# A change to a kernel

A Trainium2 kernel in raw Bass. Each change is traced through the code before it is run; then its result is given, and at the end why.

## The inputs

The reference program's inputs, by name, type and shape:

~~~text
x: float32 [8, 512, 512]
ctx_1024: float32 [8, 77, 512]
L0_xattn_Wq: float32 [512, 512]
L0_xattn_bq: float32 [512]
L0_xattn_Wk: float32 [512, 512]
L0_xattn_bk: float32 [512]
L0_xattn_Wv: float32 [512, 512]
L0_xattn_bv: float32 [512]
L0_xattn_Wo: float32 [512, 512]
L0_xattn_bo: float32 [512]
L0_ffn_ln1_weight: float32 [512]
L0_ffn_ln1_bias: float32 [512]
L0_ffn_ln2_weight: float32 [512]
L0_ffn_ln2_bias: float32 [512]
L0_ffn_qkv_weight: float32 [768, 512]
L0_ffn_proj_weight: float32 [512, 512]
L0_ffn_router_weight: float32 [512, 8]
L0_ffn_moe_w1: float32 [8, 512, 1024]
L0_ffn_moe_w2: float32 [8, 1024, 512]
~~~

## The kernel

This version passes the check below. Parts that the changes do not touch are left out, as marked.

~~~python
from contextlib import ExitStack
import concourse.bass as bass
from concourse import mybir
F32 = mybir.dt.float32
F32R = mybir.dt.float32r
I32 = mybir.dt.int32
ALU = mybir.AluOpType
ACT = mybir.ActivationFunctionType
X = mybir.AxisListType.X
P = 128
S = 8
L = 512
D = 512
KT = D // P
H = 16
DH = D // H
SK = 77
NKV = 4
HQ = H // NKV
QKV = D + 2 * NKV * DH
NC = L // P
NT = S * NC
N = S * L
E = 8
F = 1024
FT = F // P
CAP = 1280
BPE = CAP // P
NBLK = E * BPE
GB = 2
GPE = BPE // GB
NG = E * GPE
EPS = 1e-5
SCALE = float(DH) ** -0.5
MASKED = -1e30
HUGE = -3e38
class At:
    def __init__(self, c, off, period=8):
        self.c, self.off, self.period = c, off, period
        self.s = off % period
        self.chunk = c + off // period
    def count(self, k, i=0):
        if isinstance(self.c, int):
            return k * (self.period * self.c + self.off) + i
        return self.c * (k * self.period) + (k * self.off + i)
    def turns(self, ring, k=16, i=0):
        return (self.c * (k * (self.period // ring))) + (k * (self.off // ring) + i)
    def within(self, n):
        return not isinstance(self.c, int) or 0 <= self.period * self.c + self.off < n
def need(engine, sem, value):
    if not isinstance(value, int) or value > 0:
        engine.wait_ge(sem, value)
def need_apart(engine, *waits):
    waits = [(sem, v if isinstance(v, int) else engine.to_reg(v)) for sem, v in waits]
    if not all(isinstance(v, int) for _, v in waits):
        engine.wait_ge(waits[0][0], 1)
    for sem, v in waits:
        need(engine, sem, v)
def bc(ap, axis, shape):
    return ap.unsqueeze(axis).to_broadcast(shape)
def build(nc, a, out):
    x2d = a["x"].rearrange("b l d -> (b l) d")
    out2d = out.rearrange("b l d -> (b l) d")
    z2d = nc.dram_tensor("normed_tokens", [N, D], F32, kind="Internal").ap()
    whole = ExitStack()
    with whole:
        def sem(name):
            return whole.enter_context(nc.semaphore(name))
        def keeper(stack):
            def sb(name, shape, dt=F32):
                return stack.enter_context(nc.sbuf_tensor(name, shape, dt))
            return sb
        sb = keeper(whole)
# ... lines 74 to 80 left out
        tables = {"rows": sb("rows", [P, NBLK], I32), "shares": sb("shares", [P, NBLK])}
# ... lines 82 to 88 left out
JOBS = [("pt", 3, 0), ("pt", 3, 1), ("xt", 1, 0), ("at", 7, 0), ("pt", 3, 2), ("pt", 3, 3), ("q", 2, 0), ("q", 2, 1),
        ("z2t", 8, 0), ("zt", 4, 0), ("pj", 7, 0), ("pv", 3, 0), ("lg", 8, 0), ("qkv", 4, 0), ("qkv", 4, 1),
        ("wo", 3, 0)]
RING = 4
PASSES = ((0, 0), (0, 1), (1, 0))
def job_places():
    places, order = {}, []
    for s in range(8):
        for job in JOBS:
            if job[0] == "q" and s % 2:
                continue
            places[s, job[0], job[2]] = len(order)
            order.append((s, job))
    assert len(order) % RING == 0
    return places, order
def build_main(nc, a, x2d, out2d, z2d, ident, logits, ln2w, ln2b, sb, sem):
# ... lines 105 to 118 left out
    with ExitStack() as st:
        def tmp(name, shape, dt=F32):
            return st.enter_context(nc.sbuf_tensor(name, shape, dt))
# ... lines 122 to 130 left out
        ps = st.enter_context(nc.psum_tensor("setup_ps", [P, 8, 512], F32))
# ... lines 132 to 139 left out
        HC = S * SK // 2
        SMALL = 9
        block = st.enter_context(nc.Block())
        @block.sync
        def _(sp):
            sp.dma_start(cx[:, :, :], a["ctx_1024"].rearrange("b s d -> s b d")).then_inc(ctx_in, 16)
            sp.dma_start(rk[:, :, :], a["L0_xattn_Wk"].rearrange("(k p) n -> p k n", p=P)).then_inc(wk_in, 16)
            sp.dma_start(rv[:, :, :], a["L0_xattn_Wv"].rearrange("(k p) n -> p k n", p=P)).then_inc(wv_in, 16)
            by_group = a["L0_ffn_qkv_weight"].rearrange("(g r) h -> r g h", g=NKV)
            sp.dma_start(rqkv[:, 0:4, :], by_group[0:P, :, :]).then_inc(qkv_in, 16)
            for g in range(NKV):
                rows = slice(g * DH, (g + 1) * DH)
                sp.dma_start(rqkv[rows, 4, :], by_group[P:P + DH, g, :]).then_inc(qkv_in, 16)
                sp.dma_start(rqkv[rows, 5, :], by_group[P + DH:P + 2 * DH, g, :]).then_inc(qkv_in, 16)
            sp.dma_start(rpj[:, :, :], a["L0_ffn_proj_weight"].rearrange("(m p) h -> p m h", p=P)).then_inc(pj_in, 16)
            sp.dma_start(rq[:, :, :], a["L0_xattn_Wq"].rearrange("(k p) n -> p k n", p=P)).then_inc(wq_in, 16)
            sp.dma_start(ro[:, :, :], a["L0_xattn_Wo"].rearrange("(k p) n -> p k n", p=P)).then_inc(wo_in, 16)
        @block.gpsimd
        def _(pool):
            pool.memset(ident[:, :], 0.0).then_inc(made, 1)
            pool.memset(mask[:, :, :], 0.0).then_inc(made, 1)
            pool.memset(expo[:, :], -0.5).then_inc(made, 1)
            pool.wait_ge(made, 3)
            pool.affine_select(out=ident[:, :], in_=ident[:, :], compare_op=ALU.not_equal, fill=1.0, base=0,
                               pattern=[[-1, P]], channel_multiplier=1).then_inc(made, 1)
            pool.affine_select(out=mask[:, 0, :], in_=mask[:, 0, :], compare_op=ALU.is_ge, fill=MASKED, base=0,
                               pattern=[[-1, SK]], channel_multiplier=1).then_inc(made, 1)
            for n, (raw_w, halves, _) in enumerate(plain):
                pool.wait_ge(split_hi, n + 1)
                pool.tensor_tensor(halves[1][:, :, :], raw_w[:, :, :], halves[0][:, :, :].bitcast(F32), ALU.subtract)
        @block.scalar
        def _(act):
            with nc.allow_non_contiguous_dma(reason="512 words of a bias as columns"):
                for dst, name in ((bq, "L0_xattn_bq"), (bk, "L0_xattn_bk"), (ln1w, "L0_ffn_ln1_weight"),
                                  (ln1b, "L0_ffn_ln1_bias"), (ln2w, "L0_ffn_ln2_weight"),
                                  (ln2b, "L0_ffn_ln2_bias")):
                    act.dma_start(dst[:, :], a[name].rearrange("(k p) -> p k", p=P)).then_inc(small_in, 16)
            act.dma_start(bv[:, :], a["L0_xattn_bv"].partition_broadcast(SK)).then_inc(small_in, 16)
            act.dma_start(bo[:, :], a["L0_xattn_bo"].partition_broadcast(P)).then_inc(small_in, 16)
            act.dma_start(wr[:, :, :], a["L0_ffn_router_weight"].rearrange("(k p) e -> p k e", p=P))\
               .then_inc(small_in, 16)
            for raw_w, halves, arrived in plain:
                act.wait_ge(arrived, 16)
                act.activation(halves[0][:, :, :], raw_w[:, :, :], ACT.Copy).then_inc(split_hi, 1)
            for n, (kind, i, h) in enumerate(jobs):
                if kind in ("qkv", "pj"):
                    act.wait_ge(mm_done, n + 1)
                    w, c0, c1 = (wpj, 0, D) if kind == "pj" else (wqkv, 512 * h, 512 if h == 0 else QKV)
                    act.activation(w[0][:, i, c0:c1], ps[:, n % 8, 0:c1 - c0], ACT.Copy).then_inc(hi_done, 1)
        @block.vector
        def _(dve):
            halves = 0
            for n, (kind, i, h) in enumerate(jobs):
                dve.wait_ge(mm_done, n + 1)
                if kind == "ctx":
                    dve.tensor_copy(cT[:, :, i * SK:(i + 1) * SK],
                                    ps[:, n % 8, 0:KT * SK].rearrange("p (k s) -> p k s", k=KT)).then_inc(evac, 1)
                elif kind == "k":
                    dve.wait_ge(small_in, 16 * SMALL)
                    dve.tensor_scalar(kT[:, i, h * HC:(h + 1) * HC], ps[:, n % 8, 0:HC], bk[:, i:i + 1], None,
                                      ALU.add).then_inc(evac, 1)
                elif kind == "v":
                    dve.tensor_tensor(va[:, i, :, :], ps[0:SK, n % 8, :].rearrange("p (h d) -> p h d", h=H),
                                      bv[:, :].rearrange("p (h d) -> p h d", h=H), ALU.add).then_inc(evac, 1)
                else:
                    halves += 1
                    dve.wait_ge(hi_done, halves)
                    w, c0, c1 = (wpj, 0, D) if kind == "pj" else (wqkv, 512 * h, 512 if h == 0 else QKV)
                    dve.tensor_tensor(w[1][:, i, c0:c1], ps[:, n % 8, 0:c1 - c0],
                                      w[0][:, i, c0:c1].bitcast(F32), ALU.subtract).then_inc(evac, 1)
        @block.tensor
        def _(pe):
            pe.wait_ge(made, 5)
            for n, (kind, i, h) in enumerate(jobs):
                need(pe, evac, n - 7)
                bank = ps[:, n % 8, :]
                if kind == "ctx":
                    if n == 0:
                        pe.wait_ge(ctx_in, 16)
                    for k in range(KT):
                        last = pe.transpose(bank[:, k * SK:(k + 1) * SK], cx[:, i, k * P:(k + 1) * P],
                                            ident[0:SK, 0:SK])
                elif kind == "k":
                    pe.wait_ge(wk_in, 16)
                    pe.wait_ge(evac, S)
                    for k in range(KT):
                        last = pe.matmul(bank[:, 0:HC], rk[:, k, i * P:(i + 1) * P],
                                         cT[:, k, h * HC:(h + 1) * HC], start=k == 0, stop=k == KT - 1)
                elif kind == "v":
                    pe.wait_ge(wv_in, 16)
                    for k in range(KT):
                        last = pe.matmul(bank[0:SK, :], cT[:, k, i * SK:(i + 1) * SK], rv[:, k, :],
                                         start=k == 0, stop=k == KT - 1)
                else:
                    if kind == "qkv":
                        pe.wait_ge(qkv_in, 16 * 9)
                        raw, m0, m1 = rqkv, 4 * h, 4 if h == 0 else 6
                    else:
                        pe.wait_ge(pj_in, 16)
                        raw, m0, m1 = rpj, 0, KT
                    for m in range(m0, m1):
                        last = pe.transpose(bank[:, (m - m0) * P:(m - m0 + 1) * P],
                                            raw[:, m, i * P:(i + 1) * P], ident[:, :])
                last.then_inc(mm_done, 1)
    xa = sb("xa", [P, 2, D])
    xc = sb("xc", [P, 2, D])
    xT = [sb("xT_hi", [P, KT, 2 * P], F32R), sb("xT_lo", [P, KT, 2 * P], F32R)]
# ... lines 247 to 276 left out
    with main_psum:
        psS = main_psum.enter_context(nc.psum_tensor("score_ps", [P, 4, 512], F32))
        psR = main_psum.enter_context(nc.psum_tensor("ring_ps", [P, RING, 512], F32))
# ... lines 280 to 297 left out
        def bank(step, kind, i=0):
            return psR[:, places[step % 8, kind, i] % RING, :]
# ... lines 300 to 315 left out
        def pipeline(engine, step):
            for i in range(8):
                step(0, i)
            with engine.Fori(1, NC) as c:
                for i in range(8):
                    step(c, i)
            for i in range(8):
                step(NC, i)
        def row0(t):
            return t.chunk * P + t.s * L
        def split_matmuls(pe, dst, lhs, rhs):
            for k in range(KT):
                for n, (l, r) in enumerate(PASSES):
                    last = pe.matmul(dst, lhs(l, k), rhs(r, k), start=k == 0 and n == 0,
                                     stop=k == KT - 1 and n == 2)
            return last
        block = main_psum.enter_context(nc.Block())
        @block.sync
        def _(sp):
            def step(c, i):
                t = At(c, i)
                if t.within(NT):
                    need(sp, s["xt_mm"], t.count(1, -1))
                    sp.dma_start(xa[:, t.s % 2, :], x2d[bass.ds(row0(t), P), :]).then_inc(xa_in[t.s % 2], 16)
                t = At(c, i - 2)
                if t.within(NT):
                    need(sp, s["x2_done"], t.count(1, -1))
                    sp.dma_start(xc[:, t.s % 2, :], x2d[bass.ds(row0(t), P), :]).then_inc(xc_in[t.s % 2], 16)
            pipeline(sp, step)
        @block.gpsimd
        def _(pool):
            def rstd(dst, var, work, chain, count):
                pool.tensor_scalar(work, var, EPS, None, ALU.add).then_inc(chain, 1)
                need(pool, chain, count)
                return pool.tensor_tensor(dst, work, expo[:, 0:1], ALU.pow)
            def key_products(t, first, last):
                n = t.s + 1
                shape = [P, n, HQ, DH]
                if first == 0:
                    need(pool, s["qkv_evac"], t.count(2, 2))
                for g in range(first, last):
                    need(pool, s["sums_k"], t.count(NKV, g - 1))
                    pool.tensor_tensor(prod_k[:, g % 2, 0:n * P].rearrange("p (t h d) -> p t h d", t=n, h=HQ),
                                       bc(qb[:, t.s % 2, g * P:(g + 1) * P].rearrange("p (h d) -> p h d", h=HQ),
                                          1, shape),
                                       bc(kc[:, 0:n, g * DH:(g + 1) * DH], 2, shape), ALU.mult)\
                        .then_inc(s["prods_k"], 1)
            def value_products(t, first, last):
                n = t.s + 1
                shape = [P, n, HQ, DH]
                if first == 0:
                    pool.wait_ge(s["v_kept"], t.count(1, 1))
                    need(pool, s["sm_p"], t.count(1, 1))
                for g in range(first, last):
                    need(pool, s["sums_v"], t.count(NKV, g - 1))
                    w = pa[:, t.s % 2, g * HQ:(g + 1) * HQ, 0:n].rearrange("p h t -> p t h")
                    pool.tensor_tensor(prod_v[:, g % 2, 0:n * P].rearrange("p (t h d) -> p t h d", t=n, h=HQ),
                                       bc(w, 3, shape), bc(vc[:, 0:n, g * DH:(g + 1) * DH], 2, shape), ALU.mult)\
                        .then_inc(s["prods_v"], 1)
            def step(c, i):
                tq, tv = At(c, i - 5), At(c, i - 6)
                if tq.within(NT):
                    key_products(tq, 0, 1)
                t = At(c, i - 4)
                if t.within(NT):
                    need_apart(pool, (s["stat_c"], t.count(1, 1)))
                    var = mvc[:, t.s, 1:2]
                    pool.tensor_scalar(wc[:, 0:1], var, 1.0 + EPS, EPS * EPS, ALU.mult, ALU.add)\
                        .then_inc(s["pool_c"], 1)
                    need(pool, s["pool_c"], t.count(4, 1))
                    pool.tensor_tensor(rcc[:, t.s % 2:t.s % 2 + 1], wc[:, 0:1], expo[:, 0:1], ALU.pow)\
                        .then_inc(s["rstd_c"], 1)
                    need_apart(pool, (s["rstd_c"], t.count(1, 1)))
                    rstd(rc[:, t.s:t.s + 1], var, wc[:, 1:2], s["pool_c"], t.count(4, 2)).then_inc(s["pool_c"], 1)
                    need_apart(pool, (s["pool_c"], t.count(4, 3)))
                    pool.tensor_scalar(shift_c[:, t.s:t.s + 1], mvc[:, t.s, 0:1], rc[:, t.s:t.s + 1], -1.0, ALU.mult,
                                       ALU.mult).then_inc(s["pool_c"], 1)
                if tq.within(NT):
                    key_products(tq, 1, 2)
                t = At(c, i)
                if t.within(NT):
                    need_apart(pool, (s["stat_x"], t.count(1, 1)))
                    rstd(rx[:, i % 2:i % 2 + 1], mvx[:, i % 2, 1:2], wx[:, :], s["pool_x"], t.count(1, 1))\
                        .then_inc(s["rstd_x"], 1)
                if tq.within(NT):
                    key_products(tq, 2, 3)
                t = At(c, i - 4)
                if t.within(NT):
                    need(pool, s["z_hi"], t.count(1, 1))
                    need(pool, s["qkv_mm"], t.count(2))
                    pool.tensor_tensor(zT[1][:, :, :], y[:, :, :], zT[0][:, :, :].bitcast(F32), ALU.subtract)\
                        .then_inc(s["z_lo"], 1)
                if tq.within(NT):
                    key_products(tq, 3, 4)
                if tv.within(NT):
                    value_products(tv, 0, 1)
                t = At(c, i - 7)
                if t.within(NT):
                    need_apart(pool, (s["stat_f"], t.count(1, 1)))
                    rstd(rf[:, t.s % 2:t.s % 2 + 1], mvf[:, t.s % 2, 1:2], wf[:, :], s["pool_f"], t.count(1, 1))\
                        .then_inc(s["rstd_f"], 1)
                if tv.within(NT):
                    value_products(tv, 1, 2)
                t = At(c, i - 3)
                if t.within(NT):
                    pool.wait_ge(xc_in[t.s % 2], t.turns(2, 16, 16))
                    pool.tensor_tensor(xc[:, t.s % 2, :], xc[:, t.s % 2, :], bo[:, :], ALU.add)\
                        .then_inc(s["bias_x"], 1)
                if tv.within(NT):
                    value_products(tv, 2, 4)
                t = At(c, i - 7)
                if t.within(NT):
                    pool.tensor_tensor(x2[:, t.s, :], x2[:, t.s, :], h1[:, :], ALU.add)\
                        .then_inc(s["base_done"], 1)
            pipeline(pool, step)
        @block.scalar
        def _(act):
            def transposed_shares(t, i, banks):
                for j in banks:
                    act.wait_ge(s["pt_mm"], t.count(4, j + 1))
                    need(act, s["pv_mm"], t.count(1))
                    act.activation(pT[:, j, :, :], bank(i, "pt", j)[0:SK, :].rearrange("p (g n) -> p g n", g=4),
                                   ACT.Copy).then_inc(s["pt_evac"], 1)
            def step(c, i):
                t = At(c, i - 3)
# ... lines 441 to 475 left out
                if t.within(NT):
# ... lines 477 to 482 left out
                    need(act, s["qkv_mm"], t.count(2))
                    act.activation(zT[0][:, :, :], y[:, :, :], ACT.Copy).then_inc(s["z_hi"], 1)
                t = At(c, i - 8)
                if t.within(NT):
                    need(act, s["base_done"], t.count(1, 1))
                    need(act, s["z2_done"], t.count(1, 1))
                    act.dma_start(out2d[bass.ds(row0(t), P), :], x2[:, t.s, :]).then_inc(base_out, 16)
                    act.dma_start(z2d[bass.ds(row0(t), P), :], z2[:, :]).then_inc(z2_out, 16)
                    act.wait_ge(s["z2t_mm"], t.count(1, 1))
                    for k in range(KT):
# ... lines 493 to 517 left out
                if t.within(NT):
                    act.wait_ge(s["lg_mm"], t.count(1, 1))
                    act.activation(logits[:, bass.ds(t.s * NC + t.chunk, 1), :],
                                   bank(i, "lg")[:, 0:E].unsqueeze(1), ACT.Copy).then_inc(s["lg_evac"], 1)
                t = At(c, i - 4)
                if t.within(NT):
                    act.wait_ge(s["qkv_mm"], t.count(2, 1))
                    need(act, s["prods_k"], t.count(NKV, -NKV))
                    act.activation(qb[:, t.s % 2, :], bank(i, "qkv", 0), ACT.Copy).then_inc(s["qkv_evac"], 1)
                    act.wait_ge(s["qkv_mm"], t.count(2, 2))
                    need(act, s["prods_k"], t.count(NKV))
# ... lines 529 to 533 left out
                if t.within(NT):
                    need(act, s["qkv_evac"], t.count(2, 2))
                    need(act, s["prods_v"], t.count(NKV))
                    act.activation(vc[:, t.s, :], vs[:, t.s % 2, :], ACT.Copy).then_inc(s["v_kept"], 1)
            pipeline(act, step)
            act.wait_ge(base_out, 16 * NT)
            act.wait_ge(z2_out, 16 * NT)
        @block.vector
        def _(dve):
            def stats(src, bn, mv, chain, count):
                dve.bn_stats(bn[:, :], src).then_inc(chain, 1)
                need_apart(dve, (chain, count))
                return dve.bn_aggr(mv, bn[:, :])
            def low_half(c, i, lag, kind, parts, hi, lo):
                t = At(c, i - lag)
                if t.within(NT):
                    dve.wait_ge(s[hi], t.count(1, 1))
                    half = slice((t.s % 2) * P, (t.s % 2) * P + P) if kind == "xt" else slice(0, P)
                    dve.tensor_tensor(parts[1][:, :, half], bank(i, kind).rearrange("p (k n) -> p k n", k=KT),
                                      parts[0][:, :, half].bitcast(F32), ALU.subtract).then_inc(s[lo], 1)
            def share_out(t, half):
                heads = slice(8 * half, 8 * half + 8)
                dve.wait_ge(s["exp_done"], t.count(4, 2 * half + 2))
                need(dve, s["shared"], t.count(2, half))
                dve.reciprocal(rec[:, heads], den[:, heads]).then_inc(s["rec_done"], 1)
                dve.wait_ge(s["rec_done"], t.count(2, half + 1))
                shares = pr[:, 2 * half:2 * half + 2, :, :].rearrange("p b g k -> p (b g) k")
                dve.tensor_tensor(shares, shares, bc(rec[:, heads], 2, [P, 8, SK]), ALU.mult).then_inc(s["shared"], 1)
            def key_sums(t, groups):
                n = t.s + 1
                for g in groups:
                    need(dve, s["prods_k"], t.count(NKV, g + 1))
                    need(dve, s["sm_exp"], t.count(1))
                    dve.tensor_reduce(sc[:, g * HQ:(g + 1) * HQ, 0:n].rearrange("p h t -> p t h"),
                                      prod_k[:, g % 2, 0:n * P].rearrange("p (t h d) -> p t h d", t=n, h=HQ),
                                      X, ALU.add).then_inc(s["sums_k"], 1)
            def value_sums(t, groups):
                n = t.s + 1
                for g in groups:
                    need(dve, s["prods_v"], t.count(NKV, g + 1))
                    need(dve, s["at_mm"], t.count(1))
                    dve.tensor_reduce(ao[:, g * P:(g + 1) * P],
                                      prod_v[:, g % 2, 0:n * P].rearrange("p (t f) -> p f t", t=n),
                                      X, ALU.add).then_inc(s["sums_v"], 1)
            def step(c, i):
# ... lines 579 to 592 left out
                if t.within(NT):
                    dve.wait_ge(s["rstd_c"], t.count(1, 1))
                    need(dve, s["zt_mm"], t.count(1))
                    dve.tensor_scalar(z[:, :], x2[:, t.s, :], mvc[:, t.s, 0:1], rcc[:, t.s % 2:t.s % 2 + 1],
                                      ALU.subtract, ALU.mult).then_inc(s["z_done"], 1)
                if tv.within(NT):
                    need(dve, s["sm_exp"], tv.count(1, 1))
# ... lines 600 to 622 left out
                if t.within(NT):
                    dve.wait_ge(s["s_mm"], t.count(1, 1))
                    scores = psS[:, :, 0:4 * SK].rearrange("p b (g k) -> p b g k", g=4)
                    if (isinstance(c, int) and c == 0) or t.off < 0:
                        m = mask[:, bass.ds(t.chunk, 1), :].unsqueeze(1).to_broadcast([P, 4, 4, SK])
                        dve.tensor_tensor(scores, scores, m, ALU.add).then_inc(s["masked"], 1)
                        dve.wait_ge(s["masked"], c * 2 + (i - 1 if isinstance(c, int) and c == 0 else 5 + i))
                    need(dve, s["exp_done"], t.count(4))
                    dve.tensor_reduce(nm[:, :].rearrange("p (b g) -> p b g", b=4), scores, X, ALU.max)\
# ... lines 632 to 635 left out
                if tq.within(NT):
# ... lines 637 to 640 left out
                    dve.tensor_tensor(sc[:, :, 0:n], sc[:, :, 0:n], bc(att_small[:, 0, :], 2, [P, H, n]),
                                      ALU.subtract).then_inc(s["sm_sub"], 1)
                if tv.within(NT):
                    value_sums(tv, (0,))
# ... lines 645 to 647 left out
                if t.within(NT):
                    dve.wait_ge(s["rstd_x"], t.count(1, 1))
                    dve.tensor_scalar(xa[:, i % 2, :], xa[:, i % 2, :], mvx[:, i % 2, 0:1], rx[:, i % 2:i % 2 + 1],
                                      ALU.subtract, ALU.mult).then_inc(s["normed_x"], 1)
                if ts.within(NT):
                    share_out(ts, 0)
# ... lines 654 to 656 left out
                if t.within(NT):
# ... lines 658 to 661 left out
                    dve.tensor_scalar(z2[:, :], h1[:, :], mvf[:, t.s % 2, 0:1], rf[:, t.s % 2:t.s % 2 + 1],
                                      ALU.subtract, ALU.mult).then_inc(s["z2_done"], 1)
                if ts.within(NT):
                    share_out(ts, 1)
# ... lines 666 to 669 left out
        def _(pe):
            def transposes(c, i, lag, kind, ready, count, src, mm):
                t = At(c, i - lag)
                if t.within(NT):
                    pe.wait_ge(s[ready], t.count(*count))
                    bank_free(pe, c, i, kind)
                    for k in range(KT):
                        last = pe.transpose(bank(i, kind)[:, k * P:(k + 1) * P], src(t)[:, k * P:(k + 1) * P],
                                            ident[:, :])
                    last.then_inc(s[mm], 1)
            def step(c, i):
# ... lines 681 to 683 left out
                for b in range(4):
                    if b == 2:
                        transposes(c, i, 1, "xt", "normed_x", (1, 1), lambda t: xa[:, t.s % 2, :], "xt_mm")
                        transposes(c, i, 7, "at", "sums_v", (NKV, NKV), lambda t: ao[:, :], "at_mm")
                    if t.within(NT):
                        if b == 2:
# ... lines 690 to 694 left out
                        last.then_inc(s["pt_mm"], 1)
                if i % 2 == 0 and At(c, i - 2).within(NT):
                    t = At(c, i - 2)
                    pe.wait_ge(s["xt_lo"], t.count(1, 2))
                    for j in range(2):
                        bank_free(pe, c, i, "q", j)
                        for m in range(2):
                            cols = slice((2 * j + m) * P, (2 * j + m + 1) * P)
                            last = split_matmuls(pe, bank(i, "q", j)[:, m * 256:(m + 1) * 256],
                                                 lambda h, k: wq[h][:, k, cols], lambda h, k: xT[h][:, k, :])
                        last.then_inc(s["q_mm"], 1)
                transposes(c, i, 8, "z2t", "z2_done", (1, 1), lambda t: z2[:, :], "z2t_mm")
# ... lines 707 to 714 left out
                if t.within(NT):
                    pe.wait_ge(s["q_evac"], At(c, i - 2 - t.s % 2).count(2, 4))
                    need(pe, s["exp_done"], t.count(4))
                    for g in range(4):
                        for b in range(4):
                            rows = slice(b * DH, (b + 1) * DH)
                            last = pe.matmul(psS[:, b, g * SK:(g + 1) * SK],
                                             qT[rows, g, (t.s % 2) * P:(t.s % 2) * P + P],
                                             kT[rows, g, t.s * SK:(t.s + 1) * SK], start=True, stop=True)
                    last.then_inc(s["s_mm"], 1)
                t = At(c, i - 3)
# ... lines 726 to 740 left out
                for k in range(KT):
                    if t.within(NT):
                        for n, (l, r) in enumerate(PASSES):
                            last = pe.matmul(bank(i, "qkv", 0), zT[l][:, k, :], wqkv[r][:, k, 0:D],
                                             start=k == 0 and n == 0, stop=k == KT - 1 and n == 2)
                        if k == KT - 1:
                            last.then_inc(s["qkv_mm"], 1)
# ... lines 748 to 763 left out
def build_routing(nc, logits, tables, weights, sb, sem):
# ... lines 765 to 767 left out
    before = sb("before", [P, P])
    ones = sb("ones", [P, P])
    ints = sb("ints", [P, P], I32)
    ints2 = sb("ints2", [P, NT], I32)
    ints3 = sb("ints3", [P, E], I32)
    best = sb("best", [P, 2, NT])
    first = sb("first", [P, 2, NT])
# ... lines 775 to 784 left out
    within = sb("within", [P, 2, NT])
    wi = sb("wi", [P, 2, NT], I32)
    qi = sb("qi", [P, 2, NT], I32)
    ri = sb("ri", [P, 2, NT], I32)
    blk = sb("blk", [P, 2, NT])
    row = sb("row", [P, 2, NT])
# ... lines 791 to 796 left out
    with ExitStack() as st:
        pp = st.enter_context(nc.psum_tensor("prefix_ps", [P, 2, 512], F32))
        pt = st.enter_context(nc.psum_tensor("table_ps", [P, 2 * NBLK], F32))
# ... lines 800 to 804 left out
        def _(pool):
            pool.iota(ints[:, :], [[1, P]], base=0, channel_multiplier=0).then_inc(made, 1)
            pool.iota(ints2[:, :], [[P, NT]], base=1, channel_multiplier=1).then_inc(made, 1)
            pool.iota(ints3[:, :], [[-1, E]], base=E, channel_multiplier=0).then_inc(made, 1)
            pool.memset(before[:, :], 1.0).then_inc(made, 1)
            pool.memset(ones[:, :], 1.0).then_inc(made, 1)
            pool.wait_ge(made, 5)
            pool.tensor_copy(ramp[:, :], ints[:, :]).then_inc(made, 1)
            pool.tensor_copy(number[:, :], ints2[:, :]).then_inc(made, 1)
            pool.tensor_copy(ranks[:, :], ints3[:, :]).then_inc(made, 1)
            pool.affine_select(out=before[:, :], in_=before[:, :], compare_op=ALU.is_gt, fill=0.0, base=0,
                               pattern=[[1, P]], channel_multiplier=-1).then_inc(made, 1)
            for j in range(CH):
                weights["low"](pool, 0, 0, j)
        @block.sync
        def _(sp):
            for j in range(CH):
                weights["load"](sp, 0, 0, 0, j)
        @block.scalar
        def _(act):
            act.wait_ge(sm, 1)
            act.activation(ex[:, :], diff[:, :], ACT.Exp).then_inc(expd, 1)
            for j in range(CH):
                weights["high"](act, 0, 0, j)
        @block.vector
        def _(dve):
            steps = [0]
            def link(instruction):
                steps[0] += 1
                instruction.then_inc(chain, 1)
                dve.wait_ge(chain, steps[0])
            dve.wait_ge(made, 9)
            shape = [P, NT, E]
            for k in range(2):
# ... lines 839 to 845 left out
                if k == 0:
                    link(dve.scalar_tensor_tensor(rest[:, :, :], hot[:, 0, :, :], HUGE, logits[:, :, :], ALU.mult,
                                                  ALU.add))
            dve.tensor_tensor(diff[:, :], best[:, 1, :], best[:, 0, :], ALU.subtract).then_inc(sm, 1)
            dve.tensor_tensor(both[:, :, :], hot[:, 0, :, :], hot[:, 1, :, :], ALU.add).then_inc(counted, 1)
            dve.wait_ge(expd, 1)
# ... lines 852 to 865 left out
            link(dve.tensor_tensor(place[:, :, :], place[:, :, :],
                                   pp[:, 1, 0:NT * E].rearrange("p (t e) -> p t e", e=E), ALU.subtract))
            for k in range(2):
                link(dve.tensor_tensor(eq[:, :, :], hot[:, k, :, :], place[:, :, :], ALU.mult))
# ... lines 870 to 879 left out
            def one_hots(k, j, tiles, count):
                shape = [P, 4, NBLK]
                dve.tensor_tensor(is_blk[:, j, :, :], bc(ramp[:, 0:NBLK], 1, shape), bc(blk[:, k, tiles], 2, shape),
                                  ALU.is_equal).then_inc(matched, 1)
                dve.tensor_tensor(hot_row[:, j, :, :], bc(ramp[:, :], 1, [P, 4, P]), bc(row[:, k, tiles], 2, [P, 4, P]),
                                  ALU.is_equal)
                dve.wait_ge(matched, count)
                dve.tensor_tensor(hot_blk[:, j, :, 0, :], is_blk[:, j, :, :], bc(number[:, tiles], 2, shape), ALU.mult)
                dve.tensor_tensor(hot_blk[:, j, :, 1, :], is_blk[:, j, :, :], bc(share[:, k, tiles], 2, shape),
                                  ALU.mult).then_inc(hots, 1)
            for k in range(2):
                with dve.Fori(0, NT // 8) as c:
                    for j in range(2):
                        dve.wait_ge(tabled, c * 8 + (NT * k + 4 * j + 4))
                        one_hots(k, j, bass.ds(c * 8 + 4 * j, 4), c * 2 + (NT // 4 * k + j + 1))
            dve.wait_ge(tabled, 2 * NT + 8)
            dve.tensor_copy(tables["shares"][:, :], pt[:, NBLK:2 * NBLK])
            link(dve.tensor_scalar(ids[:, :], pt[:, 0:NBLK], 0.0, 2.0 * N, ALU.is_equal, ALU.mult))
            link(dve.scalar_tensor_tensor(idc[:, :], pt[:, 0:NBLK], -1.0, ids[:, :], ALU.add, ALU.add))
            dve.tensor_copy(tables["rows"][:, :], idc[:, :])
        @block.tensor
        def _(pe):
            pe.sem_inc(tabled, 8)
            pe.wait_ge(made, 9)
            pe.wait_ge(counted, 1)
            flat = both[:, :, :].rearrange("p t e -> p (t e)")
            pe.matmul(pp[:, 0, 0:NT * E], before[:, :], flat, start=True, stop=True)
            pe.matmul(pp[:, 1, 0:NT * E], ones[:, :], flat, start=True, stop=True).then_inc(prefixed, 1)
            for n in range(2 * NT):
                if n % 4 == 0:
                    pe.wait_ge(hots, n // 4 + 1)
                pe.matmul(pt[:, :], hot_row[:, n // 4 % 2, n % 4, :],
                          hot_blk[:, n // 4 % 2, n % 4, :, :].rearrange("p a b -> p (a b)"),
                          start=n == 0, stop=n == 2 * NT - 1).then_inc(tabled, 1)
CH = 8
PER = 2 * GPE
def expert_weights(a, sb, sem):
    w1 = [[sb(f"w1_{p}{h}", [P, KT, F], F32R) for h in range(2)] for p in range(2)]
    w2 = [[sb(f"w2_{p}{h}", [P, FT, D], F32R) for h in range(2)] for p in range(2)]
    raw = sb("raw", [P, 2, F])
    raw_in = [sem(f"raw_in{i}") for i in range(2)]
    s = {n: sem("e_" + n) for n in ("w_hi", "w_lo", "fc1_mm", "fc2_mm")}
    def weight_piece(p, half, j):
        if j < 4:
            return w1[p][half][:, j, :]
        return w2[p][half][:, 2 * (j - 4):2 * (j - 4) + 2, :].rearrange("p f n -> p (f n)")
    def weights_free(engine, c, p, j):
        if isinstance(c, int) and c == 0:
            return
        last = At(c, GPE * p - GPE - 1, PER)
        if j < 4:
            engine.wait_ge(s["fc1_mm"], last.count(4, 4))
        else:
            engine.wait_ge(s["fc2_mm"], last.count(GB, GB))
    def load(sp, e, c, p, j):
        n = At(c, CH * p + j, 2 * CH)
        need(sp, s["w_lo"], n.count(1, -1))
        if j < 4:
            sp.dma_start(raw[:, j % 2, :], a["L0_ffn_moe_w1"].rearrange("e (k p) f -> (e k) p f", p=P)
                         [bass.ds(e * KT + j, 1), :, :].rearrange("a p f -> (a p) f"))\
              .then_inc(raw_in[j % 2], 16)
        else:
            src = a["L0_ffn_moe_w2"].rearrange("e (q f p) n -> (e q) p f n", f=2, p=P)
            sp.dma_start(raw[:, j % 2, :].rearrange("p (f n) -> p f n", f=2),
                         src[bass.ds(e * 4 + (j - 4), 1), :, :, :].rearrange("a p f n -> (a p) f n"))\
              .then_inc(raw_in[j % 2], 16)
    def high(act, c, p, j):
        n = At(c, CH * p + j, 2 * CH)
        act.wait_ge(raw_in[j % 2], At(c, (CH * p + j) // 2, CH).count(16, 16))
        weights_free(act, c, p, j)
        act.activation(weight_piece(p, 0, j), raw[:, j % 2, :], ACT.Copy).then_inc(s["w_hi"], 1)
    def low(pool, c, p, j):
        n = At(c, CH * p + j, 2 * CH)
        pool.wait_ge(s["w_hi"], n.count(1, 1))
        weights_free(pool, c, p, j)
        pool.tensor_tensor(weight_piece(p, 1, j), raw[:, j % 2, :],
                           weight_piece(p, 0, j).bitcast(F32), ALU.subtract).then_inc(s["w_lo"], 1)
    return {"w1": w1, "w2": w2, "load": load, "high": high, "low": low, "counts": s}
def build_experts(nc, out2d, z2d, ident, ln2w, ln2b, tables, weights, sb, sem):
    w1, w2, load, high, low = (weights[n] for n in ("w1", "w2", "load", "high", "low"))
    xg = sb("xg", [P, 2, GB, D])
    yk = sb("yk", [P, 2, GB * P])
    xT = [sb("gT_hi", [P, KT, GB * P], F32R), sb("gT_lo", [P, KT, GB * P], F32R)]
    gl = sb("gl", [P, 2, 2 * GB * P])
    hT = [[sb(f"hT_{p}{h}", [P, FT, GB * P], F32R) for h in range(2)] for p in range(2)]
    og = sb("og", [P, GB, D])
    idx = sb("idx", [P, GPE, GB], I32)
    W = GB * P
    with ExitStack() as st:
        pT = st.enter_context(nc.psum_tensor("gather_ps", [P, GB, 512], F32))
        pH = st.enter_context(nc.psum_tensor("hidden_ps", [P, 4, 512], F32))
        pY = st.enter_context(nc.psum_tensor("expert_ps", [P, GB, 512], F32))
        names = ("cleared copied scattered xt_mm yk_done xt_hi xt_lo gelu h_hi h_lo "
                 "summed").split()
        s = {**weights["counts"], **{n: sem("e_" + n) for n in names}}
        gathered = [sem(f"e_gathered{i}") for i in range(2)]
        block = st.enter_context(nc.Block())
        def pipeline(engine, step):
            for i in range(PER):
                step(0, i)
            with engine.Fori(1, NG // PER) as c:
                for i in range(PER):
                    step(c, i)
            for i in range(PER):
                step(NG // PER, i)
        def col(g, b):
            return bass.ds(g.count(GB, b), 1)
        @block.sync
        def _(sp):
            for j in range(CH):
                load(sp, 1, 0, 1, j)
            with sp.Fori(1, E // 2) as c:
                for p in range(2):
                    for j in range(CH):
                        load(sp, c * 2 + p, c, p, j)
        def weights_free(engine, c, p, j):
            if isinstance(c, int) and c == 0:
                return
            last = At(c, GPE * p - GPE - 1, PER)
            if j < 4:
                engine.wait_ge(s["fc1_mm"], last.count(4, 4))
            else:
                engine.wait_ge(s["fc2_mm"], last.count(GB, GB))
        def split_pieces(c, i):
            p, g = divmod(i, GPE)
            if isinstance(c, int) and (c == E // 2 or (c == 0 and p == 0)):
                return []
            at = (0, 2, 4, 6, 7, 8)
            return [(c, p, j) for j in range(at[g], at[g + 1])]
        @block.gpsimd
        def _(pool):
            def rows(g, k):
                return bass.IndirectOffsetOnAxis(ap=idx[:, g.s % GPE, k:k + 1], axis=0)
            def step(c, i):
                g = At(c, i - 4, PER)
                if g.within(NG):
                    pool.tensor_copy(idx[:, g.s % GPE, :], tables["rows"][:, bass.ds(g.count(GB), GB)])\
                        .then_inc(s["copied"], 1)
                    need_apart(pool, (s["copied"], g.count(1, 1)), (s["xt_mm"], g.count(1, -1)))
                    for k in range(GB):
                        pool.indirect_dma_start(out=xg[:, g.s % 2, k, :], out_offset=None, in_=z2d[:, :],
                                                in_offset=rows(g, k), bounds_check=N - 1,
                                                oob_is_err=False).then_inc(gathered[g.s % 2], 16)
                for piece in split_pieces(c, i):
                    low(pool, *piece)
                g = At(c, i - 7, PER)
                if g.within(NG):
                    need_apart(pool, (s["summed"], g.count(GB, GB)))
                    for k in range(GB):
                        pool.indirect_dma_start(out=out2d[:, :], out_offset=rows(g, k), in_=og[:, k, :],
                                                in_offset=None, bounds_check=N - 1, oob_is_err=False,
                                                compute_op=ALU.add).then_inc(s["scattered"], 16)
            pool.memset(xg[:, :, :, :], 0.0).then_inc(s["cleared"], 1)
            pool.wait_ge(s["cleared"], 1)
            pipeline(pool, step)
            pool.wait_ge(s["scattered"], 32 * NG)
        @block.scalar
        def _(act):
            def step(c, i):
                g = At(c, i - 6, PER)
                if g.within(NG):
                    for q in range(4):
                        act.wait_ge(s["fc1_mm"], g.count(4, q + 1))
                        need(act, s["h_lo"], g.count(4, q - 1))
                        act.activation(gl[:, q % 2, :], pH[:, q, :], ACT.Gelu_apprx_tanh).then_inc(s["gelu"], 1)
                g = At(c, i - 5, PER)
                if g.within(NG):
                    for k in range(KT):
                        act.wait_ge(s["yk_done"], g.count(KT, k + 1))
                        need(act, s["fc1_mm"], g.count(4))
                        act.activation(xT[0][:, k, :], yk[:, k % 2, :], ACT.Copy).then_inc(s["xt_hi"], 1)
                for piece in split_pieces(c, i):
                    high(act, *piece)
            pipeline(act, step)
        @block.vector
        def _(dve):
            def step(c, i):
                g = At(c, i - 6, PER)
                if g.within(NG):
                    par = g.s % 2
                    for q in range(4):
                        dve.wait_ge(s["gelu"], g.count(4, q + 1))
                        need(dve, s["fc2_mm"], g.count(GB, -GB))
                        o = [hT[par][h][:, 2 * q:2 * q + 2, :].rearrange("p f n -> p (f n)") for h in range(2)]
                        dve.tensor_copy(o[0], gl[:, q % 2, :]).then_inc(s["h_hi"], 1)
                        dve.wait_ge(s["h_hi"], g.count(4, q + 1))
                        dve.tensor_tensor(o[1], gl[:, q % 2, :], o[0].bitcast(F32), ALU.subtract)\
                           .then_inc(s["h_lo"], 1)
                g = At(c, i - 5, PER)
                if g.within(NG):
                    dve.wait_ge(s["xt_mm"], g.count(1, 1))
                    for k in range(KT + 1):
                        if k < KT:
                            need(dve, s["xt_lo"], g.count(KT, k - 1))
                            dve.tensor_scalar(yk[:, k % 2, :].rearrange("p (b n) -> p b n", b=GB),
                                              pT[:, :, k * P:(k + 1) * P], ln2w[:, k:k + 1], ln2b[:, k:k + 1],
                                              ALU.mult, ALU.add).then_inc(s["yk_done"], 1)
                        if k > 0:
                            dve.wait_ge(s["xt_hi"], g.count(KT, k))
                            dve.tensor_tensor(xT[1][:, k - 1, :], yk[:, (k - 1) % 2, :],
                                              xT[0][:, k - 1, :].bitcast(F32), ALU.subtract).then_inc(s["xt_lo"], 1)
                g = At(c, i - 7, PER)
                if g.within(NG):
                    for k in range(GB):
                        dve.wait_ge(s["fc2_mm"], g.count(GB, k + 1))
                        need(dve, s["scattered"], g.count(32))
                        dve.tensor_scalar(og[:, k, :], pY[:, k, :], tables["shares"][:, col(g, k)], None, ALU.mult)\
                           .then_inc(s["summed"], 1)
            dve.memset(pH[:, :, :], 0.0)
            dve.memset(pY[:, :, :], 0.0)
            pipeline(dve, step)
        @block.tensor
        def _(pe):
            def first_row(g):
                return pe.value_load(tables["rows"][0:1, bass.ds(g.count(GB), 1)], min_val=0, max_val=2 * N)
            def step(c, i):
                g = At(c, i - 6, PER)
                if g.within(NG):
                    row = first_row(g)
                    p = g.s // GPE
                    if g.s % GPE == 0:
                        pe.wait_ge(s["w_lo"], c * (2 * CH) + (CH * (g.off // GPE) + 4))
                    pe.wait_ge(s["xt_lo"], g.count(KT, KT))
                    with pe.If(row < N):
                        for q in range(4):
                            need(pe, s["gelu"], g.count(4, q - 3))
                            for f in range(2):
                                cols = slice((2 * q + f) * P, (2 * q + f + 1) * P)
                                for k in range(KT):
                                    for n, (l, r) in enumerate(PASSES):
                                        last = pe.matmul(pH[:, q, f * W:(f + 1) * W], w1[p][l][:, k, cols],
                                                         xT[r][:, k, :], start=k == 0 and n == 0,
                                                         stop=k == KT - 1 and n == 2)
                            last.then_inc(s["fc1_mm"], 1)
                    with pe.Else():
                        need(pe, s["gelu"], g.count(4))
                        pe.sem_inc(s["fc1_mm"], 4)
                g = At(c, i - 5, PER)
                if g.within(NG):
                    pe.wait_ge(gathered[g.s % 2], g.turns(2, 32, 32))
                    need(pe, s["yk_done"], g.count(KT))
                    for k in range(GB):
                        for m in range(KT):
                            last = pe.transpose(pT[:, k, m * P:(m + 1) * P], xg[:, g.s % 2, k, m * P:(m + 1) * P],
                                                ident[:, :])
                    last.then_inc(s["xt_mm"], 1)
                g = At(c, i - 7, PER)
                if g.within(NG):
                    row = first_row(g)
                    p = g.s // GPE
                    par = g.s % 2
                    if g.s % GPE == 0:
                        pe.wait_ge(s["w_lo"], c * (2 * CH) + (CH * (g.off // GPE) + CH))
                    pe.wait_ge(s["h_lo"], g.count(4, 4))
                    with pe.If(row < N):
                        for k in range(GB):
                            need(pe, s["summed"], g.count(GB, k - 1))
                            for f in range(FT):
                                for n, (l, r) in enumerate(PASSES):
                                    last = pe.matmul(pY[:, k, :], hT[par][l][:, f, k * P:(k + 1) * P],
                                                     w2[p][r][:, f, :], start=f == 0 and n == 0,
                                                     stop=f == FT - 1 and n == 2)
                            last.then_inc(s["fc2_mm"], 1)
                    with pe.Else():
                        need(pe, s["summed"], g.count(GB))
                        pe.sem_inc(s["fc2_mm"], GB)
            pipeline(pe, step)
NAMES = ["x", "ctx_1024", "L0_xattn_Wq", "L0_xattn_bq", "L0_xattn_Wk", "L0_xattn_bk", "L0_xattn_Wv",
# ... lines 1148 to 1150 left out
def kernel(**inputs):
# ... lines 1152 to 1156 left out
    for name in NAMES:
        v = np.ascontiguousarray(inputs[name])
        arrays[name + "_dram"] = v
        aps[name] = nc.dram_tensor(name + "_dram", v.shape, mybir.dt.from_np(v.dtype), kind="ExternalInput").ap()
    out = nc.dram_tensor("out_dram", (S, L, D), F32, kind="ExternalOutput").ap()
    build(nc, aps, out)
    result = run_bass_kernel_spmd(nc, [arrays], core_ids=[0])
    return result.results[0]["out_dram"]
~~~

## The check

Each version is built for the chip and then run in the instruction-level simulator with its race detector on. The run must end, and the outputs must be finite and agree with the reference within bounds. A version can fail by a data race, a semaphore race, a deadlock, NaN or inf, wrong values, a read of memory that it has not written, or a refusal by the build. The simulator fills memory that was never written with NaN and refuses most reads of bytes that still belong to an earlier tile.

## Change 1, to the kernel above

~~~diff
--- before.py
+++ after.py
@@ -913,6 +913,11 @@
                           start=n == 0, stop=n == 2 * NT - 1).then_inc(tabled, 1)
 CH = 8
 PER = 2 * GPE
+TURN = (2, 3, 1, 4, 0)
+def table_col(g, b):
+    e, turn = divmod(g.s, GPE)
+    at = At(g.c, g.off - turn + TURN[turn], PER)
+    return at.count(GB, b)
 def expert_weights(a, sb, sem):
     w1 = [[sb(f"w1_{p}{h}", [P, KT, F], F32R) for h in range(2)] for p in range(2)]
     w2 = [[sb(f"w2_{p}{h}", [P, FT, D], F32R) for h in range(2)] for p in range(2)]
@@ -959,7 +964,7 @@
     w1, w2, load, high, low = (weights[n] for n in ("w1", "w2", "load", "high", "low"))
     xg = sb("xg", [P, 2, GB, D])
     yk = sb("yk", [P, 2, GB * P])
-    xT = [sb("gT_hi", [P, KT, GB * P], F32R), sb("gT_lo", [P, KT, GB * P], F32R)]
+    xT = [[sb(f"gT_{p}{h}", [P, KT, GB * P], F32R) for h in range(2)] for p in range(2)]
     gl = sb("gl", [P, 2, 2 * GB * P])
     hT = [[sb(f"hT_{p}{h}", [P, FT, GB * P], F32R) for h in range(2)] for p in range(2)]
     og = sb("og", [P, GB, D])
@@ -983,7 +988,7 @@
             for i in range(PER):
                 step(NG // PER, i)
         def col(g, b):
-            return bass.ds(g.count(GB, b), 1)
+            return bass.ds(table_col(g, b), 1)
         @block.sync
         def _(sp):
             for j in range(CH):
@@ -1011,9 +1016,9 @@
             def rows(g, k):
                 return bass.IndirectOffsetOnAxis(ap=idx[:, g.s % GPE, k:k + 1], axis=0)
             def step(c, i):
-                g = At(c, i - 4, PER)
+                g = At(c, i - 3, PER)
                 if g.within(NG):
-                    pool.tensor_copy(idx[:, g.s % GPE, :], tables["rows"][:, bass.ds(g.count(GB), GB)])\
+                    pool.tensor_copy(idx[:, g.s % GPE, :], tables["rows"][:, bass.ds(table_col(g, 0), GB)])\
                         .then_inc(s["copied"], 1)
                     need_apart(pool, (s["copied"], g.count(1, 1)), (s["xt_mm"], g.count(1, -1)))
                     for k in range(GB):
@@ -1042,12 +1047,12 @@
                         act.wait_ge(s["fc1_mm"], g.count(4, q + 1))
                         need(act, s["h_lo"], g.count(4, q - 1))
                         act.activation(gl[:, q % 2, :], pH[:, q, :], ACT.Gelu_apprx_tanh).then_inc(s["gelu"], 1)
-                g = At(c, i - 5, PER)
+                g = At(c, i - 4, PER)
                 if g.within(NG):
                     for k in range(KT):
                         act.wait_ge(s["yk_done"], g.count(KT, k + 1))
-                        need(act, s["fc1_mm"], g.count(4))
-                        act.activation(xT[0][:, k, :], yk[:, k % 2, :], ACT.Copy).then_inc(s["xt_hi"], 1)
+                        need(act, s["fc1_mm"], g.count(4, -4))
+                        act.activation(xT[g.s % 2][0][:, k, :], yk[:, k % 2, :], ACT.Copy).then_inc(s["xt_hi"], 1)
                 for piece in split_pieces(c, i):
                     high(act, *piece)
             pipeline(act, step)
@@ -1065,7 +1070,7 @@
                         dve.wait_ge(s["h_hi"], g.count(4, q + 1))
                         dve.tensor_tensor(o[1], gl[:, q % 2, :], o[0].bitcast(F32), ALU.subtract)\
                            .then_inc(s["h_lo"], 1)
-                g = At(c, i - 5, PER)
+                g = At(c, i - 4, PER)
                 if g.within(NG):
                     dve.wait_ge(s["xt_mm"], g.count(1, 1))
                     for k in range(KT + 1):
@@ -1076,8 +1081,8 @@
                                               ALU.mult, ALU.add).then_inc(s["yk_done"], 1)
                         if k > 0:
                             dve.wait_ge(s["xt_hi"], g.count(KT, k))
-                            dve.tensor_tensor(xT[1][:, k - 1, :], yk[:, (k - 1) % 2, :],
-                                              xT[0][:, k - 1, :].bitcast(F32), ALU.subtract).then_inc(s["xt_lo"], 1)
+                            dve.tensor_tensor(xT[g.s % 2][1][:, k - 1, :], yk[:, (k - 1) % 2, :],
+                                              xT[g.s % 2][0][:, k - 1, :].bitcast(F32), ALU.subtract).then_inc(s["xt_lo"], 1)
                 g = At(c, i - 7, PER)
                 if g.within(NG):
                     for k in range(GB):
@@ -1091,7 +1096,7 @@
         @block.tensor
         def _(pe):
             def first_row(g):
-                return pe.value_load(tables["rows"][0:1, bass.ds(g.count(GB), 1)], min_val=0, max_val=2 * N)
+                return pe.value_load(tables["rows"][0:1, bass.ds(table_col(g, 0), 1)], min_val=0, max_val=2 * N)
             def step(c, i):
                 g = At(c, i - 6, PER)
                 if g.within(NG):
@@ -1108,13 +1113,13 @@
                                 for k in range(KT):
                                     for n, (l, r) in enumerate(PASSES):
                                         last = pe.matmul(pH[:, q, f * W:(f + 1) * W], w1[p][l][:, k, cols],
-                                                         xT[r][:, k, :], start=k == 0 and n == 0,
+                                                         xT[g.s % 2][r][:, k, :], start=k == 0 and n == 0,
                                                          stop=k == KT - 1 and n == 2)
                             last.then_inc(s["fc1_mm"], 1)
                     with pe.Else():
                         need(pe, s["gelu"], g.count(4))
                         pe.sem_inc(s["fc1_mm"], 4)
-                g = At(c, i - 5, PER)
+                g = At(c, i - 4, PER)
                 if g.within(NG):
                     pe.wait_ge(gathered[g.s % 2], g.turns(2, 32, 32))
                     need(pe, s["yk_done"], g.count(KT))
~~~

### Trace

1. Hunks in order.
 - `TURN` and `table_col`: a new permutation of the five groups of an expert, giving a column of `tables`.
 - `xT` becomes two pairs of tiles, `gT_00` to `gT_11`, each [128, 4, 256] F32R.
 - `col` uses `table_col` for `tables["shares"]`.
 - Pool gather lag 4 becomes 3, and its source columns are permuted. It touches `idx`, `xg`, `copied` and `gathered`.
 - ACT high-half lag 5 becomes 4, its wait on `fc1_mm` becomes `count(4, -4)`, and it writes `xT[g.s % 2][0]`.
 - DVE low-half lag 5 becomes 4, on `xT[g.s % 2]`.
 - PE `first_row` is permuted, fc1 reads `xT[g.s % 2]`, and the transposes move to lag 4.

2. Indices. NG = 40, GPE = 5, PER = 10, GB = 2. Group 0: s = 0, turn 0, off 0 + 2, so columns 4 and 5. Middle, Fori c = 1, i = 0 at lag 3: off = -3, s = 7, turn 2, off becomes -3 - 2 + 1 = -4, so columns c*20 - 8 = 12 and 13, which is table group 6 for group 7, inside expert 1 (5..9). Last, group 39: turn 4 gives 35, columns 70 and 71. The tuple is a permutation of 0..4, so every group is visited once. Gather rows, shares and `first_row` all call the same function with the same `g.s`, so they agree for one group at every lag.

3. Do empty groups ahead of full ones break the `If`/`Else` pair? An empty table column holds 0 - 1 + 2N = 2N - 1, which is at least N, so `Else` runs. There `need(pe, s["gelu"], g.count(4))` holds the bare `sem_inc` until every earlier gelu is done, and each gelu waited for its matmuls. The fc2 side waits `summed` at `g.count(GB)`. No increment overtakes a matmul. If group 0 is empty, `pH` and `pY` hold the memset zeros and `xg` the cleared zeros. Out-of-range rows are dropped by `bounds_check=N - 1`. Closed.

4. Is `xT` safe with two slots? Group g writes slot g % 2 after `fc1_mm` reaches 4g - 4, so fc1 of groups 0..g-2 is complete. For g = 2 the value is 4, exactly group 0. The period 10 is even, so parity survives the loop edge. The low half on DVE follows `xt_hi`, which follows that wait. The reader fc1 waits `xt_lo` at 4g + 4. Writer and reader use the same `g.s % 2`. Closed by `need(act, s["fc1_mm"], g.count(4, -4))`.

5. `pT`, `yk` and `xg`. The transposes of g wait `yk_done` at 4g, so the one `pT` is emptied. `yk` is guarded by `xt_lo` at 4g + k - 1. The gather of g into `xg[g % 2]` waits `xt_mm` at g - 1, so group g - 2 is transposed. `gathered` is per parity: group 4 waits 32*2 + 32 = 96, its third turn. Closed.

6. Deadlock? At step s: Pool gathers s-3 and scatters s-7; PE does fc1 of s-6, transposes s-4, fc2 of s-7; ACT and DVE do hidden s-6, then halves s-4, then DVE sums s-7. PE's transposes at step s need Pool's gather from step s-1. That gather needed `xt_mm` for group s-6, from PE step s-2. ACT at step s needs fc1 of s-6, which is first in PE's step s and needs halves made at step s-2. Pool's scatter at step s needs `summed` from DVE step s, which needs the scatter from step s-1. `split_pieces` at step 10c waits for fc1 of 10c - 6, again first in PE's step 10c. No cycle appears.

7. Space in bytes per partition. `w1` 65536, `w2` 65536, `raw` 8192, `xg` 8192, `yk` 2048, `xT` 16384, `gl` 4096, `hT` 32768, `og` 4096, `idx` 40: 206888. The visible persistent tiles are `ident` 512, `logits` 1024, tables 640 and `ln2w`/`ln2b` 32: 209096. The Trainium skill's SBUF page gives about 208 KiB usable, leaving about 3,700. Some allocation lines are left out, so this cannot be made exact, but nothing visible exceeds the limit.

8. `idx` has GPE = 5 slots, and its lag changed while the scatter's did not. The write is `pool.tensor_copy(idx[:, g.s % GPE, :], ...)` at step g+3. The last readers are the scatters, `out_offset=rows(g, k)`, at the end of step g+7. Slot g % 5 is rewritten for group g+5 at step g+8, as the first Pool instruction of that step. First case: step 7 ends with the two scatters of group 0 reading `idx[:, 0, 0:1]` and `idx[:, 0, 1:2]`. Step 8 opens with group 5's copy into `idx[:, 0, :]`.

9. What orders that copy after the scatter's reads? The copy has no wait in front of it. `need_apart(pool, (s["copied"], ...), (s["xt_mm"], ...))` stands after it. The scatter of group 0 was preceded by `summed` at 2, which says only that scatters before group 0 are done. Completion of group 0's scatter is `scattered` at 32. DVE needs that for group 1's `summed`, and Pool reads that `summed` only at the end of step 8, after the copy.

10. In the old text the copy for group 5 stood at step 9. Pool had by then passed `summed` for group 1 at the end of step 8, which implied `scattered` at 32. The shortened lag removes exactly this transitive ordering, with no new slot or wait to replace it.

11. Could Pool's program order serve? The Trainium skill's GPSIMD Engine Reference says consecutive Pool instructions are not a barrier between Q7 cores. It also says a pair of cores generates the descriptors of a DMA. The copy runs on all eight cores, each on its own 16 partitions, so some may overwrite `idx` while the offsets over 128 partitions are still being read. Issue of the DMA is not its completion either. The order is missing, and it recurs for every group from 0 to 34, on the loop's trips as well.

12. Is a late read harmful in value? Group 5's rows would replace group 0's, sending sums to wrong tokens. That depends on timing, while the missing order is there on every schedule.

13. Weighing: permutation, `xT`, `pT`, the semaphore counts and progress close; space closes on visible lines. The remaining fault is the unordered reuse of `idx` one step after its scatter. The forecast is a data race on `idx`, first between group 0's scatter and group 5's copy. The doubt is whether the simulator counts the offsets as read at issue on Pool.

Verdict before the run: it fails with a data race (chance of passing: 27 in 100).

### Result

The version failed with a data race.

~~~text
RaceCondition: Single-core race (core 0)
WRITE(idx) without proper synchronization with prior op READ(idx) that updates e_scattered to 16, but this WRITE only waited on e_scattered >= 0.
Prior Instruction I-8064 :  PL DMACopy out=[dt.float32@out_dram_set:[[512, 4096], [1, 512]]] in=[dt.float32@og_set:[[1024, 128], [1, 512]], dt.int32@idx_set:[[10, 128], [1, 1]], R[Pool_val_4095_8062]] queue=qPoolDynamic mode=Copy oob_is_err=False cce_op=AluOpType.add single_packet=False ant_dge_precooked=False  update:S[e_scattered]+=16
Current Instruction I-8068 :  PL TensorCopy out=[dt.int32@idx_set:[[10, 128], [1, 2]]] in=[dt.int32@rows_set+14:[[80, 128], [1, 2]]]  update:S[e_copied]++1
~~~

## Trying a fix

Steps 8 to 11 found this fault. The message's READ(idx), updating e_scattered to 16, is group 0's first scatter; its WRITE(idx) is the copy from column 14, `TURN[0]` for group 5, waiting e_scattered >= 0. A wait on scatters through group g - 5 before the copy supplies the order without space.

~~~diff
--- before.py
+++ after.py
@@ -1019,4 +1019,5 @@
                 g = At(c, i - 3, PER)
                 if g.within(NG):
+                    need(pool, s["scattered"], g.count(32, -128))
                     pool.tensor_copy(idx[:, g.s % GPE, :], tables["rows"][:, bass.ds(table_col(g, 0), GB)])\
                         .then_inc(s["copied"], 1)
~~~

Group g's copy now waits for 32(g - 4): 32 for group 5, 96 for group 7 at the loop's entry, 1120 for group 39. Pool issued exactly those scatters by the end of the preceding step, so no later increment can fill the count and no cycle arises. Earlier gathers from the slot are covered by `xt_mm`. No space is added. The remaining risk is a second fault in the permutation or the two `xT` slots that the race hid. Chance of passing: 87 in 100.

The patched version passed the check.

The run confirms that the wait before the copy closes the race and that the permutation, the paired `xT` and the shifted lags pass together; it tests none of them alone, nor a chip. The patch cures the fault. It gives up an overlap: Pool holds group g's copy and gather, and the rest of that step behind them, until both scatters of group g - 5 have landed.

## Why change 1 failed

The rule, from the code and the message, is that an engine may rewrite a slot that a DMA or another engine reads only after that read is complete, as a wait on the reader's semaphore, or another wait or an explicit drain that implies it, shows. At lag 4 the `summed` wait of the preceding step implied it. A chip is likely harmed too (not run), since the Trainium skill's GPSIMD Engine Reference says that consecutive Pool instructions do not hold the Q7 cores together.

The trace in hindsight. Steps 8 to 10 decided it and hold. Step 7's total rests partly on left-out lines: the allocations of `ident`, `logits`, `ln2w` and `ln2b` are not printed. The patched version, with the same tiles as the failing one, was built and ran, which settles that doubt. The message settles step 13's doubt for the checker: it does not take the offsets as read at issue on Pool.

To carry over. When a pipeline lag is shortened, recompute for each ring buffer the step of its last reader and of its next write. Where the reader is a DMA or another engine, check that a wait or an explicit drain passed before an engine's write implies that reader's completion, an indirect DMA's offset reads included.
